# A change to a kernel

A Trainium2 kernel in raw Bass. Each change is traced through the code before it is run; then its result is given, and at the end why.

## The inputs

The reference program's inputs, by name, type and shape:

~~~text
x: float32 [1, 256, 1024]
ctx_4096: float32 [1, 4096, 1024]
L0_xattn_Wq: float32 [1536, 1024]
L0_xattn_Wk: float32 [384, 1024]
L0_xattn_Wv: float32 [384, 1024]
L0_xattn_Wo: float32 [1024, 1536]
L0_attn_w_q: float32 [1024, 1024]
L0_attn_w_k: float32 [1024, 1024]
L0_attn_w_v: float32 [1024, 1024]
L0_attn_w_out: float32 [1024, 1024]
L0_ffn_route_w: float32 [8, 1024]
L0_ffn_A: float32 [8, 16, 1024]
L0_ffn_Bw: float32 [8, 1024, 16]
L1_xattn_Wq: float32 [1024, 1024]
L1_xattn_Wk: float32 [1024, 256]
L1_xattn_Wv: float32 [1024, 256]
L1_xattn_Wo: float32 [1024, 1024]
L1_attn_Wq: float32 [1024, 1024]
L1_attn_Wk: float32 [1024, 256]
L1_attn_Wv: float32 [1024, 256]
L1_attn_Wo: float32 [1024, 1024]
L1_attn_cos: float32 [1024, 32]
L1_attn_sin: float32 [1024, 32]
L1_ffn_rmsnorm_weight: float32 [1024]
L1_ffn_Wg: float32 [2752, 1024]
L1_ffn_Wu: float32 [2752, 1024]
L1_ffn_Wd: float32 [1024, 2752]
~~~

## The kernel

This version passes the check below. Parts that the changes do not touch are left out, as marked.

~~~python
from collections import namedtuple
from contextlib import ExitStack
import numpy as np
import concourse.bass as bass
from concourse import mybir
F32 = mybir.dt.float32
F32R = mybir.dt.float32r
BF16 = mybir.dt.bfloat16
ALU = mybir.AluOpType
ACT = mybir.ActivationFunctionType
AX_X = mybir.AxisListType.X
P = 128
BANK = 512
ROUND = 12582912.0
QMAX = 127.0
T, D, CTX = 256, 1024, 4096
TT, KT = T // P, D // P
FF = 2752
FT = -(-FF // P)
NQ = 2 * FT + KT
H0, KV0, HD0 = 16, 4, 96
G0 = H0 // KV0
KV1, HD1, G1 = 8, 32, 4
# ... lines 24 to 30 stand in the diff
LATENT = """stage_in0 stage_in1 stage_in2 stage_in3 turned xnT_act xnT_dve q_made q_high_set q_split
    w_high_set w_split c_high_set c_split made k_high_set v_high_set bank_read
    k_sent0 k_sent1 k_sent2 v0_sent0 v0_sent1 v1_sent0 v1_sent1 ones_set tops_turned top_high_set tops_split
    tops_placed""".split()
CROSS = """kv_in0 kv_in1 kv_in2 kv_in3 key_ones scored exped low_set weighed raw_set acc_read normed out_high out_split
    wf_in0 wf_in1 inverted shifted rounded group_turned group_copied spilled0 spilled1""".split()
# ... lines 37 to 44 stand in the diff
LORA = "rank_in turned xnT_act xnT_dve routed hidden_turned hiddenT_set lora_made lora_read".split()
class Flag:
    def __init__(self, semaphore):
        self.semaphore, self.total, self.base = semaphore, 0, 0
    def up(self, step=1):
        self.total += step
        return self.semaphore, step
    def at(self, n):
        return self.semaphore, self.base + n
    def now(self):
        return self.semaphore, self.total
def flags(kind, names, semaphores):
    return namedtuple(kind, names)(*[Flag(z) for z in semaphores[:len(names)]])
def follow(kind, names, earlier):
    own = flags(kind, names, [f.semaphore for f in earlier])
    for mine, before in zip(own, earlier):
        mine.total = mine.base = before.total
    return own
# ... lines 63 to 65 left out
        for half in range(2):
# ... lines 67 to 76 left out
    for first in (0, 4):
# ... lines 78 to 80 left out
WO0, WQ_A, WK_A, WV_A, WO_A, WO1, WQ_B, WKV_B, WO_B = 0, 16, 24, 32, 40, 48, 56, 64, 68
ROUTE, LORA_B, WQ1 = 24, 25, 26
def build(nc, a, out):
    pe, act, dve, pool, sp = nc.tensor, nc.scalar, nc.vector, nc.gpsimd, nc.sync
# ... lines 85 to 88 left out
    k1_high = scratch("k1_high", [KV1 * HD1, CTX], F32)
    k1_low = scratch("k1_low", [KV1 * HD1, CTX], F32)
    v0_high = scratch("v0_high", [KV0, P, NS0, VW], F32)
    v0_low = scratch("v0_low", [KV0, P, NS0, VW], F32)
    v1_dram = scratch("v1_dram", [P, CTX // P, V1W], F32)
# ... lines 94 to 96 left out
    with ExitStack() as ctx:
        def sb(stack, name, shape, dtype=F32, side="left"):
            return stack.enter_context(nc.sbuf_tensor(name, shape, dtype, side=side))
        def new(stage, names):
            return [ctx.enter_context(nc.semaphore(f"{stage}_{n}")) for n in names]
        psum = ctx.enter_context(nc.psum_tensor("psum", [P, 8, BANK], F32))
# ... lines 103 to 109 left out
        ident = sb(ctx, "ident", [P, P])
# ... lines 111 to 149 left out
        def dve_layernorm(n, xn):
            dve_moments()
            dve_variance(1e-5)
            r = dve_inverse_root(n)
            for t in range(TT):
                done = dve.tensor_scalar(xn[t], x[:, t, :], moments[:, t, 0:1], r[:, t:t + 1],
                                         ALU.subtract, ALU.mult)
            done.then_inc(*s.xn_set.up())
# ... lines 158 to 184 left out
        def sp_panel(p):
            source, width, k, _ = plan[p]
            if p >= 3:
                if plan[p - 3][3]:
                    sp.wait_ge(*s.unit_split.at(panel_unit(p - 3) + 2))
                elif p - 3 < WQ1:
                    sp.wait_ge(*s.panel_read.at(p - 3 - ROUTE + 1))
                else:
                    sp.wait_ge(*second.q_made.at(4 if p - 3 < WQ1 + 2 else 8))
            sp.dma_start(panel[p % 3][0:k, 0:width], source).then_inc(*panels_in[p % 3].up(16))
# ... lines 195 to 222 left out
        def pe_linear(stationary, u0, halves, banks):
            per = len(stationary) // 2
            for u in range(halves * per):
                k, n = u % per * 2, u // per
                pe_unit(u0 + u, k, stationary, [banks[TT * n + t] for t in range(TT)], u % per == per - 1)
                if u == per - 1:
                    stationary = [(high, low, None) for high, low, _ in stationary]
# ... lines 230 to 240 left out
        def dve_output(u0, per, ahead, upto, banks):
            for u in range(2 * per):
                if u % per == per - 1:
                    dve.wait_ge(*s.unit_read.at(u0 + u + 1))
                    for t in range(TT):
                        dve_add_to_x(u // per, t, banks[TT * (u // per) + t])
                if u0 + u + ahead < upto:
                    dve_split(u0 + u + ahead)
        def dve_invert_row(rows, result, turned, few, read_flag):
            n = rows.shape[-1]
            dve.transpose(turned, rows).then_inc(*read_flag.up())
            dve.wait_ge(*read_flag.now())
            dve.reciprocal(few, turned.rearrange("p (b j) -> p b j", j=32)[:, :, 0]).then_inc(*s.small.up())
            dve.wait_ge(*s.small.now())
            dve.transpose(result, few.unsqueeze(2).broadcast_to([32, n // 32, 32])).then_inc(*s.small.up())
# ... lines 256 to 259 left out
        CH = 256
# ... lines 261 to 266 left out
        def latent_stage():
# ... lines 268 to 295 left out
                def maximum():
                    if pending:
                        steps.append(("max", *pending.pop(0)))
# ... lines 299 to 423 left out
            def scalar_program():
# ... lines 425 to 439 left out
                turn, made = 0, 0
                for n in range(NCH):
# ... lines 442 to 444 left out
                    for what, i, j, k in chunk_steps(n):
# ... lines 446 to 451 left out
                        elif what == "k":
# ... lines 453 to 455 left out
                            act.wait_ge(*b.made.at(made))
                            if n:
                                act.wait_ge(*b.made.at(made_to[n - 1]))
                                act.wait_ge(*k_sent[i].at(K_SENDS[i] * n))
                            act.activation(k_out[i][0][0:m, 0:tiles, :], src, ACT.Copy).then_inc(*b.k_high_set.up())
                        elif what == "vmm" and k == 0:
                            both = turn % 8, (turn + 1) % 8
                            turn += 2
                        elif what == "v":
# ... lines 465 to 471 stand in the diff
                                           psum[:, both[0], 0:KV0 * HD0].rearrange("p (h d) -> p h d", h=KV0),
                                           ACT.Copy).then_inc(*b.v_high_set.up())
                act.wait_ge(*b.tops_turned.at(1))
                act.activation(top_high[:], psum[0:32, 0, 0:P], ACT.Copy).then_inc(*b.top_high_set.up())
            def vector_program():
                nonlocal tops_at
# ... lines 478 to 482 left out
                for i in range(1, KT // 2, 2):
                    dve.wait_ge(*b.turned.at(i + 1))
                    dve.tensor_copy(xnT[:, 2 * i:2 * i + 2, :], bank_pair(i)).then_inc(*b.xnT_dve.up())
                for h in range(H0):
# ... lines 487 to 490 left out
                    if h % 2:
                        i = h // 2
                        w, _ = arrived("w", i)
# ... lines 494 to 499 left out
                turn, made, k_highs, v_highs = 0, 0, 0, 0
                for n in range(NCH):
# ... lines 502 to 505 left out
                    for what, i, j, k in chunk_steps(n):
# ... lines 507 to 518 left out
                        elif what == "k":
# ... lines 520 to 525 left out
                            dve.tensor_tensor(low, src, high.bitcast(F32), ALU.subtract).then_inc(*b.bank_read.up())
                        elif what == "vmm" and k == 0:
                            both = turn % 8, (turn + 1) % 8
                            turn += 2
                        elif what == "v":
# ... lines 531 to 534 left out
                            low_made = dve.tensor_tensor(
                                low, psum[:, both[0], 0:KV0 * HD0].rearrange("p (h d) -> p h d", h=KV0),
                                high.bitcast(F32), ALU.subtract)
                            if latents:
                                low_made.then_inc(*b.bank_read.up())
                                continue
# ... lines 541 to 549 stand in the diff
                dve.wait_ge(*b.top_high_set.at(1))
                dve.tensor_tensor(top_low[:], psum[0:32, 0, 0:P], top_high[:].bitcast(F32),
                                  ALU.subtract).then_inc(*b.tops_split.up())
            def gpsimd_program():
# ... lines 554 to 561 stand in the diff
                    if n >= 4:
                        earlier, e = order[n - 4]
                        if earlier == "q":
                            sp.wait_ge(*b.q_made.at(e + 1))
                        elif earlier == "w":
# ... lines 567 to 569 left out
                    if what == "q":
                        destination, source = staged[n % 4][:, 0:KT * HD0], a["wq0"][i]
                    elif what == "w":
                        destination, source = staged[n % 4][:], a["wkv"][i]
                    else:
                        destination = staged[n % 4][:, 0:4 * CH]
                        source = a["ctxT"][i // 2, :, i % 2 * 4 * CH:(i % 2 + 1) * 4 * CH]
                    sp.dma_start(destination, source).then_inc(*stage_in[n % 4].up(16))
# ... lines 578 to 580 left out
                read = 0
# ... lines 582 to 749 left out
                def soften(n):
                    both = psum[:, 2 * (n % 2):2 * (n % 2) + 2, :].rearrange("p b n -> p (b n)")
                    act.wait_ge(*c.scored.at(n + 1))
                    if n >= 3:
                        act.wait_ge(*c.weighed.at(2 * (n - 2)))
                    if n >= 2:
                        act.wait_ge(*c.low_set.at(n - 1))
                    act.activation(probs_high[n % 3][:], both, ACT.Exp, scale=scale)
                    act.activation(probs[n % 2][:], both, ACT.Exp, scale=scale).then_inc(*c.exped.up())
# ... lines 759 to 792 left out
                def outputs_low(kv):
                    cols = slice(kv * G0 * T, (kv + 1) * G0 * T)
                    dve.wait_ge(*c.out_high.at(kv + 1))
                    dve.tensor_tensor(q_low[0:HD0, cols], raw[:], q_high[0:HD0, cols].bitcast(F32),
                                      ALU.subtract).then_inc(*c.out_split.up())
# ... lines 798 to 966 left out
        def causal_stage(name, f, norm, heads, kv_heads, hd, scale, interleaved, cos_dram, sin_dram, units, ahead, upto,
# ... lines 968 to 1122 left out
                def split(u):
                    if u < upto:
                        act_split(u)
# ... lines 1126 to 1191 left out
            def vector_program():
# ... lines 1193 to 1222 left out
                def split(u):
                    if u < upto:
                        dve_split(u)
# ... lines 1226 to 1281 left out
                for h in range(0, heads + 4, 2):
                    if h < heads:
# ... lines 1284 to 1291 left out
                        tops = top[:, turn].rearrange("p h t -> p (h t)")
# ... lines 1293 to 1307 left out
            def gpsimd_program():
                wait_pool()
                pool.wait_ge(*s.x_added.at(before))
                pool.memset(qz[:], 0.0).then_inc(*f.zeroed.up())
            def sync_program():
                sp.wait_ge(*s.x_added.at(before))
                for dst, src in ((cos[:], cos_dram), (sin[:], sin_dram), (mask, a["mask"])):
                    sp.dma_start(dst, src).then_inc(*f.tables_in.up(16))
                for p in panels:
                    sp_panel(p)
# ... lines 1318 to 1321 left out
            tensor_program()
            phase.close()
# ... lines 1324 to 1333 stand in the diff
            hidden = sb(phase, "hidden_e", [P, TT, E_ * R])
            hiddenT = sb(phase, "hiddenT_e", [P, T])
            width = E_ + E_ * R
            route_w, lora_w = panel[ROUTE % 3], panel[LORA_B % 3]
            before = s.x_added.total
# ... lines 1339 to 1372 left out
            def vector_program():
# ... lines 1374 to 1377 left out
                for t in range(TT):
                    top, first = best[:, t, 0:1], best[:, t, 1:2]
# ... lines 1380 to 1388 left out
                    dve.tensor_reduce(first, ranks, AX_X, ALU.max).then_inc(*s.small.up())
                    dve.wait_ge(*s.small.now())
                    dve.tensor_scalar(weights, ranks, first, top, ALU.is_equal, ALU.mult).then_inc(*s.small.up())
# ... lines 1392 to 1398 left out
                        dve.wait_ge(*(s.panel_read.at(2) if n == 1 and t == 1 else lora.lora_made.at(2 * n + t + 1)))
                        dve_add_to_x(n, t, 4 + 2 * n + t)
# ... lines 1401 to 1406 stand in the diff
            vector_program()
            scalar_program()
# ... lines 1409 to 1500 stand in the diff
                        p = WQ1 + 2 * n + i
                        pe.wait_ge(*panels_in[p % 3].at(16 * (p // 3 + 1)))
# ... lines 1503 to 1563 stand in the diff
                    act.wait_ge(*f.turned.at(i + 1))
                    act.activation(xnT_parts[i // 2][:, i % 2 * 2 * T:(i % 2 + 1) * 2 * T], psum[:, 4 + i, :],
# ... lines 1566 to 1726 stand in the diff
            sync_program()
            vector_program()
# ... lines 1729 to 1746 left out
        def sp_chunk(i):
            n = min(4, FT - 4 * i)
            whole = n if 4 * i + n < FT else n - 1
            for which in range(2):
                first = which * FT + 4 * i
                tile, flag = gate_up[i % 2][:, which, :], chunk_in[i % 2]
# ... lines 1753 to 1986 left out
    P_, KT = 128, 8
# ... lines 1988 to 2032 left out
~~~

## The check

Each version is built for the chip and then run in the instruction-level simulator with its race detector on. The run must end, and the outputs must be finite and agree with the reference within bounds. A version can fail by a data race, a semaphore race, a deadlock, NaN or inf, wrong values, a read of memory that it has not written, or a refusal by the build. The simulator fills memory that was never written with NaN and refuses most reads of bytes that still belong to an earlier tile.

## Change 1, to the kernel above

~~~diff
--- before.py
+++ after.py
@@ -24,7 +24,7 @@
 S0 = CTX + T
 NS0 = S0 // P
 VW = P
-V1W = KV1 // 2 * 3 * HD1
+V1W = KV1 * HD1
 E_, R = 8, 16
 SHARED = """x_in const_in scales_set ident_b_set small variance deviation xn_set
     panel_in0 panel_in1 panel_in2 panel_read unit_high unit_split unit_read x_added x_stats""".split()
@@ -37,8 +37,9 @@
 CAUSAL = """tables_in zeroed turned xnT_high_set xnT_split mask_set rot_read rot_done v_taken
     q_turned placed_act placed_dve k_turned kT_act kT_dve scored topped exped probs_turned moved_act moved_dve
     weighed o_set o_turned o_high_set o_split""".split()
-SECOND = """k_in0 k_in1 v_in key_ones turned xnT_set q_made q_high_set q_low_set q_copied max_made max_read neg_set
-    neg_turned t_high_set t_split tops_in scored exped weighed odd_set acc_read normed o_high_set o_split""".split()
+SECOND = """k_in0 k_in1 rep_in0 rep_in1 rep_in2 rep_in3 q_in0 q_in1 v_in0 v_in1 ones_set turned xnT_set q_made
+    q_high_set q_low_set max_made max_read neg_set neg_turned t_high_set tops_in scored exped added weighed summed
+    upper_set products_read sums_read normed o_high_set o_split""".split()
 FFN = """gain_in scales_turned scales_copied scales_sent scales_in chunk_in0 chunk_in1 down_in x_rounded
     ints_set turned intsT_set made gate_scaled gate_bent up_scaled mixed hid_rounded hid_set hid_turned
     hid_copied product_made product_scaled out_set out_sent""".split()
@@ -465,7 +466,7 @@
                             made += 1
                             act.wait_ge(*b.made.at(made))
                             if n == 0:
-                                act.wait_ge(*b.ones_set.at(6))
+                                act.wait_ge(*b.ones_set.at(4))
                             else:
                                 act.wait_ge(*v0_sent[i].at(32 * n))
                             act.activation(v0_out[i][0][:, :, 0:HD0],
@@ -541,9 +542,7 @@
                             if n:
                                 dve.wait_ge(*v1_sent[i].at(16 * n))
                             dve.tensor_copy(
-                                v1_out[i][:].rearrange("p (q b d) -> p q b d", b=3, d=HD1)[:, :, 0:3:2, :],
-                                psum[:, both[1], 0:KV1 * HD1].rearrange("p (q b d) -> p q b d", b=2, d=HD1)
-                            ).then_inc(*b.bank_read.up())
+                                v1_out[i][:], psum[:, both[1], 0:V1W]).then_inc(*b.bank_read.up())
                 dve.wait_ge(*b.bank_read.now())
                 dve.tensor_reduce(neg_top0[:], top0[:], AX_X, ALU.max, negate=True).then_inc(*s.small.up())
                 tops_at = s.small.total
@@ -554,8 +553,6 @@
                 for high, low in v0_out:
                     pool.memset(high[:, :, HD0:VW].bitcast(F32), 1.0).then_inc(*b.ones_set.up())
                     pool.memset(low[:, :, HD0:VW].bitcast(F32), 0.0).then_inc(*b.ones_set.up())
-                for v in v1_out:
-                    pool.memset(v[:], 1.0).then_inc(*b.ones_set.up())
             def sync_program():
                 def load(n):
                     what, i = order[n]
@@ -1324,10 +1321,39 @@
         causal_stage("d", first_causal, 2, 16, 16, 64, 0.125, True, a["cos_a"], a["sin_a"], (WQ_A, WK_A, WV_A, WO_A), 4,
                      WO1, range(13, 27), lambda: None, lambda: None, lambda: None)
         unit_stack.close()
+        NS1 = CTX // P
+        REP = 1024
+        second = follow("Second", SECOND, [*b, *[Flag(z) for z in new("second", SECOND[len(LATENT):])]])
+        attn1 = ExitStack()
+        probs = sb(attn1, "probs_f", [P, 6, G1 * T])
+        k_rows = [sb(attn1, f"k_rows{i}", [3 * HD1 + 1, CTX], F32R) for i in range(2)]
+        k_four = [sb(attn1, f"k_four{i}", [P, REP], F32R) for i in range(CTX // REP)]
+        v_pair = [sb(attn1, f"v_pair{i}", [P, NS1, 2 * HD1]) for i in range(2)]
+        k_in = (second.k_in0, second.k_in1)
+        rep_in = (second.rep_in0, second.rep_in1, second.rep_in2, second.rep_in3)
+        v_in = (second.v_in0, second.v_in1)
+        def sp_load_keys(kv):
+            rows, k = slice(kv * HD1, (kv + 1) * HD1), k_rows[kv % 2]
+            if kv >= 2:
+                sp.wait_ge(*second.scored.at(2 * NS1 * (kv - 1)))
+            for first, source in ((0, k1_high), (HD1, k1_high), (2 * HD1, k1_low)):
+                sp.dma_start(k[first:first + HD1, :].bitcast(F32), source[rows, :]).then_inc(*k_in[kv % 2].up(16))
+        def sp_load_four(kv, piece):
+            rows, at = slice(kv * HD1, (kv + 1) * HD1), slice(piece * REP, (piece + 1) * REP)
+            if kv:
+                sp.wait_ge(*second.max_made.at(16 * (kv - 1) + 4 * (piece + 1)))
+            for g in range(G1):
+                sp.dma_start(k_four[piece][g * HD1:(g + 1) * HD1, :].bitcast(F32),
+                             k1_high[rows, at]).then_inc(*rep_in[piece].up(16))
+        def sp_load_values(pair):
+            if pair >= 2:
+                sp.wait_ge(*second.weighed.at(NS1 // 2 * 2 * (pair - 1)))
+            sp.dma_start(v_pair[pair % 2][:],
+                         v1_dram[:, :, pair * 2 * HD1:(pair + 1) * 2 * HD1]).then_inc(*v_in[pair % 2].up(16))
         def lora_stage():
             phase = ExitStack()
-            xn = sb(phase, "xn_e", [P, TT, D])
-            xnT = sb(phase, "xnT_e", [P, KT, T])
+            xn = probs[:, 0:2, :]
+            xnT = probs[:, 2:4, :].rearrange("p a (k n) -> p (a k) n", n=T)
             rank = sb(phase, "rank", [P, E_])
             chosen = sb(phase, "chosen", [P, TT, 2, E_])
             best = sb(phase, "best", [P, TT, 2])
@@ -1401,6 +1427,10 @@
             def sync_program():
                 sp.wait_ge(*s.x_added.at(before))
                 sp.dma_start(rank[:], a["rank"]).then_inc(*lora.rank_in.up(16))
+                for piece in range(CTX // REP):
+                    sp_load_four(0, piece)
+                sp_load_keys(0)
+                sp_load_values(0)
                 sp_panel(27)
                 sp_panel(28)
             sync_program()
@@ -1409,92 +1439,119 @@
             tensor_program()
             phase.close()
         lora_stage()
-        NS1 = CTX // P
-        NC1 = CTX // BANK
-        second = follow("Second", SECOND, b)
         def second_stage():
             f = second
-            phase = ExitStack()
-            q_rows = sb(phase, "q_rows", [3 * HD1 + 2, KV1, G1 * T], F32R)
-            k_rows = [sb(phase, f"k_rows{i}", [3 * HD1 + 2, CTX], F32R) for i in range(2)]
-            v_all = sb(phase, "v_all", [P, NS1, V1W])
-            probs = [sb(phase, f"probs_f{i}", [P, G1 * T]) for i in range(4)]
+            phase = attn1
+            q_nat_high = sb(phase, "q_nat_high", [P, KV1, T], F32R)
+            q_nat_low = sb(phase, "q_nat_low", [P, KV1, T], F32R)
+            q_rows = [sb(phase, f"q_rows{i}", [3 * HD1 + 1, G1 * T], F32R) for i in range(2)]
+            added = [sb(phase, f"added{i}", [P, G1 * T]) for i in range(4)]
+            ones = sb(phase, "ones_f", [P, HD1])
             odd = sb(phase, "odd_f", [2 * HD1, G1 * T])
-            inverse = sb(phase, "inverse_f", [2 * HD1, G1 * T])
+            inverse = sb(phase, "inverse_f", [2 * HD1, BANK])
             sums = sb(phase, "sums_f", [HD1, BANK])
             few = sb(phase, "few_f", [HD1, BANK // 32])
-            top1 = sb(phase, "top1", [P, G1 * TT, NC1])
+            top1 = sb(phase, "top1", [P, G1, TT, CTX // BANK])
             neg_top1 = sb(phase, "neg_top1", [P, G1 * TT])
             t_high = sb(phase, "t_high", [G1 * TT, P], F32R)
-            t_low = sb(phase, "t_low", [G1 * TT, P], F32R)
             oT_high = sb(phase, "oT_high_f", [P, KV1, T], F32R)
             oT_low = sb(phase, "oT_low_f", [P, KV1, T], F32R)
             unit_tiles["fg"] = [[sb(unit_stack, f"panel_fg{i}{part}", [P, 2 * BANK], F32R, "right") for part in "hl"]
                                 for i in range(2)]
-            k_in = (f.k_in0, f.k_in1)
-            xn_parts, xnT_parts = probs[0:2], probs[2:4]
+            q_in = (f.q_in0, f.q_in1)
+            xn_parts = [probs[:, t, :] for t in range(TT)]
+            xnT_parts = [probs[:, 2 + i, :] for i in range(2)]
             before = s.x_added.total
-            JOBS = G1 * TT * NC1
             scale = float(HD1 ** -0.5)
+            PRODUCTS, SUMS, MAXIMA = 2, 3, 4
             PAIRS = KV1 * NS1 // 2
-            first_pair, last_pair = 2, NS1 // 2 - 4
-            spread = last_pair - first_pair + 1
-            ahead_from = PAIRS - NS1 // 4
-            def beside(pair, i):
-                some = [m for m in range(JOBS) if first_pair + m * spread // JOBS == pair]
-                return some[i * len(some) // 4:(i + 1) * len(some) // 4]
+            PER = NS1 // 2
+            QUADS = 16
+            ahead_from = PAIRS - 8
+            def quads_by(pair):
+                return min(QUADS * KV1, pair + QUADS + 2 + (pair >= 4) + (pair >= 8))
+            def quad_of(n):
+                return n // QUADS, n % QUADS // TT, n % TT
             def tensor_program():
-                made = 0
-                def maximum(kv, m):
-                    nonlocal made
-                    rows, chunk = divmod(m, NC1)
-                    bank = 6 + m % 2
-                    if m == 0:
-                        pe.wait_ge(*k_in[kv % 2].at(48 * (kv // 2 + 1)))
-                        pe.wait_ge(*f.q_low_set.at(4 * kv + 4))
-                        pe.wait_ge(*f.q_copied.at(kv + 1))
+                quads = 0
+                def maxima():
+                    nonlocal quads
+                    kv, chunk, t = quad_of(quads)
+                    piece, at = chunk * BANK // REP, chunk * BANK % REP
+                    if chunk % (REP // BANK) == 0 and t == 0:
+                        pe.wait_ge(*rep_in[piece].at(64 * (kv + 1)))
+                    if quads % QUADS == 0:
+                        pe.wait_ge(*f.q_high_set.at(kv + 1))
                         if kv:
-                            pe.wait_ge(*f.t_split.at(kv))
-                    if made >= 2:
-                        pe.wait_ge(*f.max_read.at(made - 1))
-                    pe.matmul(psum[:, bank, :], q_rows[0:3 * HD1, kv, rows * P:(rows + 1) * P],
-                              k_rows[kv % 2][0:3 * HD1, chunk * BANK:(chunk + 1) * BANK], start=True,
-                              stop=True).then_inc(*f.max_made.up())
-                    made += 1
-                def place_rows(kv):
+                            pe.wait_ge(*f.t_high_set.at(kv))
+                    if quads:
+                        pe.wait_ge(*f.max_read.at(quads))
+                    for g in range(G1):
+                        rows = slice(g * HD1, (g + 1) * HD1)
+                        done = pe.matmul(psum[:, MAXIMA + g, :], q_nat_high[rows, kv, t * P:(t + 1) * P],
+                                         k_four[piece][rows, at:at + BANK], start=True, stop=True)
+                    done.then_inc(*f.max_made.up())
+                    quads += 1
+                def turn_tops(kv):
                     pe.wait_ge(*f.neg_set.at(kv + 1))
-                    pe.transpose(psum[0:G1 * TT, 6, 0:P], neg_top1[:], ident[:]).then_inc(*f.neg_turned.up())
+                    pe.transpose(psum[0:G1 * TT, MAXIMA, 0:P], neg_top1[:], ident[:]).then_inc(*f.neg_turned.up())
                 def scores(n):
                     kv, sn = divmod(n, NS1)
                     if sn == 0:
-                        pe.wait_ge(*f.tops_in.at(32 * (kv + 1)))
-                        if kv == 0:
-                            pe.wait_ge(*f.key_ones.at(2))
-                    if n >= 2:
-                        pe.wait_ge(*f.exped.at(n - 1))
+                        pe.wait_ge(*k_in[kv % 2].at(48 * (kv // 2 + 1)))
+                        pe.wait_ge(*q_in[kv % 2].at(192 * (kv // 2 + 1)))
+                        pe.wait_ge(*f.tops_in.at(16 * (kv + 1)))
                     for half in range(2):
-                        done = pe.matmul(psum[:, 2 * (n % 2) + half, :], k_rows[kv % 2][:, sn * P:(sn + 1) * P],
-                                         q_rows[:, kv, half * BANK:(half + 1) * BANK], start=True, stop=True)
-                    done.then_inc(*f.scored.up())
-                def weigh(n, half):
-                    kv, sn = divmod(n, NS1)
-                    if half == 0:
-                        pe.wait_ge(*f.exped.at(n + 2))
-                    if n == 0 and half == 0:
-                        pe.wait_ge(*f.v_in.at(16))
-                    if sn == 0 and kv:
-                        pe.wait_ge(*f.acc_read.at(2 * kv - 1 + half))
-                    for i in range(2):
-                        col = kv // 2 * 3 * HD1 + kv % 2 * HD1
-                        done = pe.matmul(psum[i * 64:(i + 1) * 64, 4 + half, :], v_all[:, sn + i, col:col + 2 * HD1],
-                                         probs[(n + i) % 4][:, half * BANK:(half + 1) * BANK],
-                                         start=sn == 0, stop=sn == NS1 - 2)
+                        block = 2 * n + half
+                        if block >= 2:
+                            pe.wait_ge(*f.exped.at(block - 1))
+                        pe.matmul(psum[:, half, :], k_rows[kv % 2][:, sn * P:(sn + 1) * P],
+                                  q_rows[kv % 2][:, half * BANK:(half + 1) * BANK], start=True,
+                                  stop=True).then_inc(*f.scored.up())
+                def weigh(pair):
+                    kv, p = divmod(pair, PER)
+                    pe.wait_ge(*f.exped.at(4 * pair + 4))
+                    if p == 0:
+                        if kv % 2 == 0:
+                            pe.wait_ge(*v_in[kv // 2 % 2].at(16 * (kv // 4 + 1)))
+                        if kv:
+                            pe.wait_ge(*f.products_read.at(kv))
+                    for e in range(2):
+                        value = v_pair[kv // 2 % 2][:, 2 * p + e, kv % 2 * HD1:(kv % 2 + 1) * HD1]
+                        for half in range(2):
+                            row = (2 * e + half) * HD1
+                            done = pe.matmul(psum[row:row + HD1, PRODUCTS, :], value,
+                                             probs[:, (2 * pair + e) % 6, half * BANK:(half + 1) * BANK],
+                                             start=p == 0, stop=p == PER - 1)
                     done.then_inc(*f.weighed.up())
+                def sum_up(n, part):
+                    first, last = n % (PER // 2) == 0, n % (PER // 2) == PER // 2 - 1
+                    at = part * T
+                    if part == 0:
+                        pe.wait_ge(*f.added.at(2 * n + 2))
+                    if first and part == 0 and n:
+                        pe.wait_ge(*f.sums_read.at(n // (PER // 2)))
+                    for e in range(2):
+                        for half in range(2):
+                            row = (2 * e + half) * HD1
+                            done = pe.matmul(psum[row:row + HD1, SUMS, at:at + T], ones[:],
+                                             added[(2 * n + e) % 4][:, half * BANK + at:half * BANK + at + T],
+                                             start=first and part == 0, stop=last,
+                                             skip_group_check=True)
+                    done.then_inc(*f.summed.up())
+                def sum_tiles(pair):
+                    pe.wait_ge(*f.exped.at(4 * pair + 4))
+                    for e in range(2):
+                        for half in range(2):
+                            row = (2 * e + half) * HD1
+                            done = pe.matmul(psum[row:row + HD1, SUMS, :], ones[:],
+                                             probs[:, (2 * pair + e) % 6, half * BANK:(half + 1) * BANK],
+                                             start=False, stop=pair == PAIRS - 1, skip_group_check=True)
+                    done.then_inc(*f.summed.up())
                 pe.wait_ge(*s.xn_set.at(4))
                 for i in range(KT // 2):
                     pe_turn(lambda t, ks: xn_parts[t][:, ks], 4 + i, i, f.turned)
                 pe.wait_ge(*f.xnT_set.at(4))
-                m = 0
                 for n in range(2):
                     both = [panel[(WQ1 + 2 * n + i) % 3] for i in range(2)]
                     for i in range(2):
@@ -1503,61 +1560,69 @@
                     for col in range(4):
                         kv = 4 * n + col
                         if n:
-                            pe.wait_ge(*f.q_low_set.at(4 * kv - 12))
+                            pe.wait_ge(*f.q_low_set.at(kv - 3))
                         for k in range(KT):
-                            if kv > 0 and m < JOBS:
-                                maximum(0, m)
-                                m += 1
+                            if kv and k % 4 == 2:
+                                maxima()
                             at = k % 4 * BANK + col * P
                             done = pe.matmul(psum[:, col, 0:T], both[k // 4][:, at:at + P],
                                              xnT_parts[k // 4][:, k % 4 * T:(k % 4 + 1) * T], start=k == 0,
                                              stop=k == KT - 1)
                         done.then_inc(*f.q_made.up())
-                while m < JOBS:
-                    maximum(0, m)
-                    m += 1
-                place_rows(0)
-                pe.wait_ge(*f.q_low_set.at(32))
+                while quads < QUADS:
+                    maxima()
+                turn_tops(0)
+                maxima()
+                pe.wait_ge(*f.q_low_set.at(KV1))
+                pe.wait_ge(*f.ones_set.at(3))
                 scores(0)
                 scores(1)
                 for pair in range(PAIRS):
-                    n = 2 * pair
-                    kv, sn = divmod(n, NS1)
-                    more = kv + 1 < KV1
-                    last = n + 2 == 2 * PAIRS
-                    for i in range(2 if last else 4):
-                        if more:
-                            for m in beside(sn // 2, i):
-                                maximum(kv + 1, m)
-                        if last:
-                            weigh(n, i)
-                        elif i < 2:
-                            scores(n + 2 + i)
-                        else:
-                            weigh(n, i - 2)
-                        if i == 2 and more and sn // 2 == last_pair + 1:
-                            place_rows(kv + 1)
+                    kv, p = divmod(pair, PER)
+                    if pair + 1 < PAIRS:
+                        scores(2 * pair + 2)
+                    weigh(pair)
+                    if pair + 1 < PAIRS:
+                        scores(2 * pair + 3)
+                    if p == 13 and kv + 1 < KV1:
+                        turn_tops(kv + 1)
+                    while quads < quads_by(pair):
+                        maxima()
+                    if pair >= 2:
+                        sum_up(pair // 2 - 1, pair % 2)
+                sum_tiles(PAIRS - 2)
+                sum_tiles(PAIRS - 1)
                 oT = [(oT_high[:, kv, :], oT_low[:, kv, :], f.o_split.at(4 * kv + 4)) for kv in range(KV1)]
-                pe.wait_ge(*f.exped.at(2 * PAIRS))
-                pe_linear(oT, WO1, 2, (0, 1, 2, 3))
+                pe.wait_ge(*f.exped.at(4 * PAIRS))
+                pe_linear(oT, WO1, 2, (0, 1, 4, 5))
             def scalar_program():
                 def tops(kv):
                     act.wait_ge(*f.neg_turned.at(kv + 1))
                     if kv:
-                        act.wait_ge(*f.tops_in.at(32 * kv))
-                    act.activation(t_high[:], psum[0:G1 * TT, 6, 0:P], ACT.Copy).then_inc(*f.t_high_set.up())
+                        act.wait_ge(*f.tops_in.at(16 * kv))
+                    act.activation(t_high[:], psum[0:G1 * TT, MAXIMA, 0:P], ACT.Copy).then_inc(*f.t_high_set.up())
                 def soften(n):
-                    act.wait_ge(*f.scored.at(n + 1))
-                    if n >= 4:
-                        act.wait_ge(*f.weighed.at(2 * (n // 2) - 2))
-                    act.activation(probs[n % 4][:],
-                                   psum[:, 2 * (n % 2):2 * (n % 2) + 2, :].rearrange("p b n -> p (b n)"),
-                                   ACT.Exp, scale=scale).then_inc(*f.exped.up())
+                    if n >= 6:
+                        act.wait_ge(*f.weighed.at(n // 2 - 2))
+                        act.wait_ge(*f.added.at(n // 2 - 2))
+                    for half in range(2):
+                        act.wait_ge(*f.scored.at(2 * n + half + 1))
+                        act.activation(probs[:, n % 6, half * BANK:(half + 1) * BANK], psum[:, half, :], ACT.Exp,
+                                       scale=scale).then_inc(*f.exped.up())
+                def upper(kv, bank):
+                    at = (bank - PRODUCTS) * BANK
+                    if bank == PRODUCTS:
+                        act.wait_ge(*f.weighed.at(PER * (kv + 1)))
+                        if kv:
+                            act.wait_ge(*f.normed.at(4 * kv))
+                    else:
+                        act.wait_ge(*f.summed.at(PER * (kv + 1)))
+                    act.activation(odd[:, at:at + BANK], psum[64:128, bank, :], ACT.Copy).then_inc(*f.upper_set.up())
                 def outputs(kv, half):
-                    vr = slice(kv % 2 * HD1, kv % 2 * HD1 + HD1)
                     for g in (2 * half, 2 * half + 1):
                         act.wait_ge(*f.normed.at(4 * kv + g + 1))
-                        act.activation(oT_high[g * HD1:(g + 1) * HD1, kv, :], inverse[vr, g * T:(g + 1) * T],
+                        act.activation(oT_high[g * HD1:(g + 1) * HD1, kv, :],
+                                       inverse[half * HD1:(half + 1) * HD1, g % 2 * T:(g % 2 + 1) * T],
                                        ACT.Copy).then_inc(*f.o_high_set.up())
                 act_deviation(4)
                 for i in range(KT // 2):
@@ -1566,161 +1631,152 @@
                                    ACT.Copy).then_inc(*f.xnT_set.up())
                 for kv in range(KV1):
                     act.wait_ge(*f.q_made.at(kv + 1))
-                    for g in range(G1):
-                        act.activation(q_rows[0:HD1, kv, g * T:(g + 1) * T], psum[g * HD1:(g + 1) * HD1, kv % 4, 0:T],
-                                       ACT.Copy).then_inc(*f.q_high_set.up())
+                    act.activation(q_nat_high[:, kv, :], psum[:, kv % 4, 0:T], ACT.Copy).then_inc(*f.q_high_set.up())
                 tops(0)
                 soften(0)
                 soften(1)
                 unit = WO1
                 for pair in range(PAIRS):
-                    n = 2 * pair
-                    kv, sn = divmod(n, NS1)
-                    if n + 2 < 2 * PAIRS:
-                        soften(n + 2)
-                        soften(n + 3)
-                    for half in range(2):
-                        if sn == NS1 - 2:
-                            cols = slice(half * BANK, (half + 1) * BANK)
-                            act.wait_ge(*f.weighed.at(n + half + 1))
-                            if kv:
-                                act.wait_ge(*f.o_split.at(4 * kv - 2 + 2 * half))
-                            act.activation(odd[:, cols], psum[64:128, 4 + half, :], ACT.Copy).then_inc(*f.odd_set.up())
-                        elif half == 0 and kv + 1 < KV1 and sn // 2 == last_pair + 1:
-                            tops(kv + 1)
-                    if kv and sn in (2, 4):
-                        outputs(kv - 1, sn // 2 - 1)
+                    kv, p = divmod(pair, PER)
+                    if pair + 1 < PAIRS:
+                        soften(2 * pair + 2)
+                    if p == PER - 1:
+                        upper(kv, PRODUCTS)
+                    if kv and p == 2:
+                        upper(kv - 1, SUMS)
+                    if pair + 1 < PAIRS:
+                        soften(2 * pair + 3)
+                    if p == 13 and kv + 1 < KV1:
+                        tops(kv + 1)
+                    if kv and p in (5, 6):
+                        outputs(kv - 1, p - 5)
                     if pair >= ahead_from and unit < WO1 + 2:
                         if unit == WO1:
                             act.wait_ge(*s.unit_read.at(WO1))
                         act_split(unit)
                         unit += 1
+                upper(KV1 - 1, SUMS)
                 outputs(KV1 - 1, 0)
                 outputs(KV1 - 1, 1)
                 act_output(WO1, KT // 2, 2, WQ_B + 2)
             def vector_program():
-                read = 0
-                def maximum(kv, m):
-                    nonlocal read
-                    rows, chunk = divmod(m, NC1)
-                    read += 1
-                    dve.wait_ge(*f.max_made.at(read))
-                    dve.tensor_reduce(top1[:, rows, chunk:chunk + 1], psum[:, 6 + m % 2, :], AX_X,
+                quads = 0
+                def maxima():
+                    nonlocal quads
+                    kv, chunk, t = quad_of(quads)
+                    quads += 1
+                    dve.wait_ge(*f.max_made.at(quads))
+                    dve.tensor_reduce(top1[:, :, t, chunk], psum[:, MAXIMA:MAXIMA + G1, :], AX_X,
                                       ALU.max).then_inc(*f.max_read.up())
-                def place_maxima(kv):
-                    dve.wait_ge(*f.max_read.now())
-                    if kv:
-                        dve.wait_ge(*f.neg_turned.at(kv))
-                    dve.tensor_reduce(neg_top1[:], top1[:], AX_X, ALU.max, negate=True).then_inc(*f.neg_set.up())
-                def place_low(kv):
-                    dve.wait_ge(*f.t_high_set.at(kv + 1))
-                    if kv:
-                        dve.wait_ge(*f.tops_in.at(32 * kv))
-                    dve.tensor_tensor(t_low[:], psum[0:G1 * TT, 6, 0:P], t_high[:].bitcast(F32),
-                                      ALU.subtract).then_inc(*f.t_split.up())
-                def take_sum(kv, half):
-                    cols = slice(half * BANK, (half + 1) * BANK)
-                    dve.wait_ge(*f.odd_set.at(2 * kv + half + 1))
-                    dve.tensor_tensor(odd[:, cols], psum[0:64, 4 + half, :], odd[:, cols],
-                                      ALU.add).then_inc(*f.acc_read.up())
+                    if quads % QUADS == 0:
+                        dve.wait_ge(*f.max_read.now())
+                        if kv:
+                            dve.wait_ge(*f.neg_turned.at(kv))
+                        dve.tensor_reduce(neg_top1[:], top1[:].rearrange("p g t c -> p (g t) c"), AX_X, ALU.max,
+                                          negate=True).then_inc(*f.neg_set.up())
+                def total(kv, bank, flag):
+                    at = slice((bank - PRODUCTS) * BANK, (bank - PRODUCTS + 1) * BANK)
+                    dve.wait_ge(*f.upper_set.at(2 * kv + bank - PRODUCTS + 1))
+                    dve.tensor_tensor(odd[:, at], psum[0:64, bank, :], odd[:, at], ALU.add).then_inc(*flag.up())
                 def normalise(kv, half):
-                    cols = slice(half * BANK, (half + 1) * BANK)
-                    vr = slice(kv % 2 * HD1, kv % 2 * HD1 + HD1)
-                    sr = slice(HD1 - kv % 2 * HD1, 2 * HD1 - kv % 2 * HD1)
-                    dve.wait_ge(*f.acc_read.at(2 * kv + half + 1))
+                    rows = slice(half * HD1, (half + 1) * HD1)
+                    dve.wait_ge(*f.sums_read.at(kv + 1))
                     dve.wait_ge(*s.small.now())
-                    dve_invert_row(odd[sr, cols], inverse[vr, cols], sums[:], few[:], s.small)
+                    dve_invert_row(odd[rows, BANK:2 * BANK], inverse[rows, :], sums[:], few[:], s.small)
                     dve.wait_ge(*s.small.now())
-                    for g in (2 * half, 2 * half + 1):
-                        at = slice(g * T, (g + 1) * T)
-                        dve.tensor_tensor(inverse[vr, at], odd[vr, at], inverse[vr, at],
+                    for i in range(2):
+                        at = slice(i * T, (i + 1) * T)
+                        dve.tensor_tensor(inverse[rows, at], odd[rows, at], inverse[rows, at],
                                           ALU.mult).then_inc(*f.normed.up())
                 def outputs_low(kv, half):
-                    vr = slice(kv % 2 * HD1, kv % 2 * HD1 + HD1)
                     for g in (2 * half, 2 * half + 1):
                         rows = slice(g * HD1, (g + 1) * HD1)
                         dve.wait_ge(*f.o_high_set.at(4 * kv + g + 1))
-                        dve.tensor_tensor(oT_low[rows, kv, :], inverse[vr, g * T:(g + 1) * T],
+                        dve.tensor_tensor(oT_low[rows, kv, :],
+                                          inverse[half * HD1:(half + 1) * HD1, g % 2 * T:(g % 2 + 1) * T],
                                           oT_high[rows, kv, :].bitcast(F32), ALU.subtract).then_inc(*f.o_split.up())
-                dve_layernorm(4, [z[:] for z in xn_parts])
-                m = 0
+                dve_layernorm(4, xn_parts)
                 for kv in range(KV1):
-                    if kv > 0:
-                        for _ in range(min(KT, JOBS - m)):
-                            maximum(0, m)
-                            m += 1
-                    for g in range(G1):
-                        cols = slice(g * T, (g + 1) * T)
-                        dve.wait_ge(*f.q_high_set.at(4 * kv + g + 1))
-                        dve.tensor_tensor(q_rows[HD1:2 * HD1, kv, cols], psum[g * HD1:(g + 1) * HD1, kv % 4, 0:T],
-                                          q_rows[0:HD1, kv, cols].bitcast(F32), ALU.subtract).then_inc(*f.q_low_set.up())
-                while m < JOBS:
-                    maximum(0, m)
-                    m += 1
-                place_maxima(0)
-                place_low(0)
+                    for _ in range(2 if kv else 0):
+                        maxima()
+                    dve.wait_ge(*f.q_high_set.at(kv + 1))
+                    dve.tensor_tensor(q_nat_low[:, kv, :], psum[:, kv % 4, 0:T], q_nat_high[:, kv, :].bitcast(F32),
+                                      ALU.subtract).then_inc(*f.q_low_set.up())
+                while quads < QUADS + 1:
+                    maxima()
                 unit = WO1
                 for pair in range(PAIRS):
-                    n = 2 * pair
-                    kv, sn = divmod(n, NS1)
-                    more = kv + 1 < KV1
-                    for i in range(4 if n + 2 < 2 * PAIRS else 2):
-                        if more:
-                            for m in beside(sn // 2, i):
-                                maximum(kv + 1, m)
-                        if i >= 2 and sn == NS1 - 2:
-                            take_sum(kv, i - 2)
-                        elif i == 2 and more and sn // 2 == last_pair + 1:
-                            place_low(kv + 1)
-                    if n + 2 == 2 * PAIRS:
-                        take_sum(kv, 0)
-                        take_sum(kv, 1)
-                    if more and sn // 2 == last_pair:
-                        place_maxima(kv + 1)
-                    if kv and sn in (4, 6):
-                        outputs_low(kv - 1, sn // 2 - 2)
-                    if kv and sn in (0, 2):
-                        normalise(kv - 1, sn // 2)
+                    kv, p = divmod(pair, PER)
+                    if p == PER - 1:
+                        total(kv, PRODUCTS, f.products_read)
+                    if kv and p == 2:
+                        total(kv - 1, SUMS, f.sums_read)
+                    while quads < quads_by(pair):
+                        maxima()
+                    if kv and p in (3, 4):
+                        normalise(kv - 1, p - 3)
+                    if kv and p in (5, 6):
+                        outputs_low(kv - 1, p - 5)
                     if pair >= ahead_from and unit < WO1 + 2:
                         dve_split(unit)
                         unit += 1
+                total(KV1 - 1, SUMS, f.sums_read)
                 normalise(KV1 - 1, 0)
                 normalise(KV1 - 1, 1)
                 outputs_low(KV1 - 1, 0)
                 outputs_low(KV1 - 1, 1)
-                dve_output(WO1, KT // 2, 2, WQ_B + 2, (0, 1, 2, 3))
+                dve_output(WO1, KT // 2, 2, WQ_B + 2, (0, 1, 4, 5))
             def gpsimd_program():
                 pool.wait_ge(*s.x_added.at(before))
+                pool.memset(ones[:], 1.0).then_inc(*f.ones_set.up())
                 for k in k_rows:
-                    pool.memset(k[3 * HD1:3 * HD1 + 2, :].bitcast(F32), 1.0).then_inc(*f.key_ones.up())
-                for kv in range(KV1):
-                    pool.wait_ge(*f.q_high_set.at(4 * kv + 4))
-                    pool.tensor_copy(q_rows[2 * HD1:3 * HD1, kv, :], q_rows[0:HD1, kv, :]).then_inc(*f.q_copied.up())
+                    pool.wait_ge(*f.ones_set.now())
+                    pool.memset(k[3 * HD1:3 * HD1 + 1, :].bitcast(F32), 1.0).then_inc(*f.ones_set.up())
+                for pair in range(PAIRS - 2):
+                    n = 2 * pair
+                    pool.wait_ge(*f.exped.at(4 * pair + 4))
+                    if pair >= 4:
+                        pool.wait_ge(*f.summed.at(2 * ((pair - 4) // 2) + 2))
+                    pool.tensor_tensor(added[pair % 4][:], probs[:, n % 6, :], probs[:, (n + 1) % 6, :],
+                                       ALU.add).then_inc(*f.added.up())
             def sync_program():
-                def load_keys(kv):
-                    rows, k = slice(kv * HD1, (kv + 1) * HD1), k_rows[kv % 2]
+                def load_queries(kv):
+                    q = q_rows[kv % 2]
+                    sp.wait_ge(*f.q_low_set.at(kv + 1))
                     if kv >= 2:
-                        sp.wait_ge(*f.weighed.at(NS1 * (kv - 1)))
-                    for first, source in ((0, k1_high), (HD1, k1_high), (2 * HD1, k1_low)):
-                        sp.dma_start(k[first:first + HD1, :].bitcast(F32), source[rows, :]).then_inc(*k_in[kv % 2].up(16))
-                def place_rows(kv):
-                    sp.wait_ge(*f.t_split.at(kv + 1))
-                    for r, top in ((0, t_high), (1, t_low)):
-                        row = 3 * HD1 + r
-                        sp.dma_start(q_rows[row:row + 1, kv, :].bitcast(F32).rearrange("o (r n) -> o r n", n=P),
-                                     top[:].bitcast(F32)).then_inc(*f.tops_in.up(16))
-                sp.wait_ge(*s.x_added.at(before))
-                load_keys(0)
-                load_keys(1)
-                sp.dma_start(v_all[:], v1_dram).then_inc(*f.v_in.up(16))
-                for p in range(29, 33):
-                    sp_panel(p)
-                place_rows(0)
-                for kv in range(KV1):
-                    if kv + 1 < KV1:
-                        place_rows(kv + 1)
+                        sp.wait_ge(*f.scored.at(2 * NS1 * (kv - 1)))
+                    for g in range(G1):
+                        rows, at = slice(g * HD1, (g + 1) * HD1), slice(g * T, (g + 1) * T)
+                        for first, source in ((0, q_nat_high), (HD1, q_nat_low), (2 * HD1, q_nat_high)):
+                            sp.dma_start(q[first:first + HD1, at].bitcast(F32),
+                                         source[rows, kv, :].bitcast(F32)).then_inc(*q_in[kv % 2].up(16))
+                def place_tops(kv):
+                    sp.wait_ge(*f.t_high_set.at(kv + 1))
+                    sp.dma_start(q_rows[kv % 2][3 * HD1:3 * HD1 + 1, :].bitcast(F32).rearrange("o (r n) -> o r n", n=P),
+                                 t_high[:].bitcast(F32)).then_inc(*f.tops_in.up(16))
+                load_queries(0)
+                sp_load_keys(1)
+                sp_load_values(1)
+                sp_panel(29)
+                load_queries(1)
+                sp_panel(30)
+                sp_load_four(1, 0)
+                sp_load_four(1, 1)
+                sp_panel(31)
+                sp_panel(32)
+                sp_load_four(1, 2)
+                sp_load_four(1, 3)
+                place_tops(0)
+                for kv in range(KV1 - 1):
+                    if kv:
+                        load_queries(kv + 1)
+                        sp_load_keys(kv + 1)
+                        if kv % 2 == 0 and kv // 2 + 1 < KV1 // 2:
+                            sp_load_values(kv // 2 + 1)
                     if kv + 2 < KV1:
-                        load_keys(kv + 2)
+                        for piece in range(CTX // REP):
+                            sp_load_four(kv + 2, piece)
+                    place_tops(kv + 1)
                 for p in range(33, 38):
                     sp_panel(p)
             gpsimd_program()
~~~

### Trace

1. Hunks in order.
   - `V1W` 384 → 256; `SECOND` renamed, 33 flags.
   - Latent: `ones_set` wait 6 → 4, one plain `v1_out` copy, the Pool memsets of `v1_out` removed.
   - `second` and `attn1` are created before `lora_stage`: `probs` (6 slots), `k_rows`, `k_four`, `v_pair`, three SP loaders.
   - Lora: `xn`, `xnT` become views of `probs`; SP starts the loads for kv 0.
   - Second stage: scores in banks 0–1, products in 2, sums in 3, maxima in 4–7; Pool adds tile pairs; new SP order; output banks (0, 1, 4, 5).

2. Flags. `LATENT` has 30 names, `SECOND` 33, so `SECOND[len(LATENT):]` adds `normed o_high_set o_split`. `follow` sets base and total from `b`; the three new ones start at 0. Does creating it before lora change a base? The old `second` took its bases from `b` after lora with the same formula, and lora's own code raises flags of `lora` and `s`, none of `b`, so the bases are the same. No mismatch.

3. Latent. Two (high, low) pairs give 4 Pool increments, matching `at(4)`. The DVE copy writes 256 columns from `psum[:, both[1], 0:V1W]`, so no byte of `v1_out` needs the removed memset. The allocation of `v1_out` and its send are left out. `v1_dram[:, :, pair * 64:...]` ends at 256 for pair 3.

4. Space per partition, KiB. Removed: q_rows 32, k_rows 32, v_all 48, probs 16, inverse 4, t_low 0.5. Added: probs 24, k_rows 32, k_four 16, v_pair 16, q_nat 16, q_rows 8, added 16, ones 0.125, inverse 2. That is 132.5 against 130.1, so second shrinks. Lora holds the 88 of the first group plus its small tiles, less than second.

5. Can the early loads overwrite live causal tiles? Lora's SP first does `sp.wait_ge(*s.x_added.at(before))`, the end of causal's output additions, which follow its matmuls. `rearrange("p a (k n) -> p (a k) n")` has strides 1024 and 256 with k = 4, so it merges into eight rows of 256. Second's layernorm rewrites slots 0–1 on DVE after DVE's own lora additions, which waited for the PE.

6. Queries and maxima. At kv ≥ 1 PE runs `maxima()` at k = 2 and 6: 14 quads by kv 7, then to 16, then one more, 17. DVE takes 2 per kv from kv 1, then up to `QUADS + 1` = 17. Query banks 0–3 are disjoint from maxima banks 4–7. Each quad waits `max_read.at(quads)`; its four matmuls use row tiles 0, 32, 64, 96 into four different banks. The Trainium skill's PSUM page forbids different row tiles in one bank at once; here the banks differ.

7. SP start-up. Panel 29 waits q_made 4, needing panels 26 and 27 only; panel 28 came in lora. `sp_load_four(1, 0)` waits max_made 4 (chunks 0–1, two t), and 6 quads precede q_made 4. `(1, 1)` waits 8, reached during kv 4 with panels 28 and 29 loaded. Pieces 2 and 3 wait 12 and 16, reached before `turn_tops(0)`. Quad 16 then waits rep_in 128, `q_high_set` 2, `t_high_set` 1, all supplied without it. No cycle.

8. Query rows: high, low, high against keys high, high, low, and row 96 holds -max against 1.0. Twelve DMAs × 16 = 192 matches `q_in`. `load_queries` waits q_low_set, which follows q_high_set. Pool's key memset at partition 96 is disjoint from the DMA rows 0–95, and `ones_set.at(3)` orders it before scores. Dropping t_low changes the shift equally in numerator and denominator.

9. Steady state, pair 18 (kv 1, p 2). `soften(38)` uses slot 2, last held by tile 32 of pair 16, and waits weighed 17 and added 17: both cover pair 16. Score blocks 76 and 77 wait exped 75 and 76, the previous user of each bank. `weigh(18)` waits exped 76, tiles 0–37. Pool pair 18 waits summed 16, n = 0–7, pairs 0–15, which frees slot 18 % 4 = 2 last used by pair 14.

10. Sums. Does part 1 with `start=False` add to old data? At n % 8 == 0 part 0 issues a start in all four quadrants. The Trainium skill (PSUM page) says a `first_mm` clears the bits of the whole bank on the quadrants written, so part 1 overwrites columns 256–511. At n = 8 PE waits sums_read 1; n = 7 part 1 ended at pair 17, ACT copies and DVE adds at pair 18 before any dependence on that sum. At the end n = 62 ends at pair 127 with 126 increments, and two `sum_tiles` make 128, matching `PER * 8`. Pool stops at pair 125, exactly where these take over.

11. Products. The four outputs are column tiles at 0, 32, 64, 96 of bank 2, disjoint partitions of one row tile set, each started once at p = 0. At p = 15 PE weighs before `scores(2 * pair + 3)`, ACT does `upper` between its softens, DVE totals, and pair 16 waits products_read 1. `upper(kv, PRODUCTS)` waits normed 4·kv, so normalise has finished with both halves of `odd`; the later SUMS copy inherits that on ACT.

12. Tops. `quads_by(12)` = 12 + 18 + 2 = 32, so kv 1 is complete before `turn_tops(1)` at pair 13. `neg_set` follows the last max_read, so bank 4 is free. ACT `tops(1)` waits tops_in 16 before rewriting `t_high`; quad 32 waits t_high_set 2. Scores of kv 1 start at pair 15 with tops_in 32. Last quad: pair 108; `turn_tops(7)`: pair 109.

13. SP loop. kv 0 refills pieces for kv 2 at max_made 20–32, then places tops 1. kv 1 waits scored 64 for q_rows[0] and k_rows[0], then max_made 36–48 (48 at pair 28), before quad 48 at pair 29. kv 2 waits weighed 32 for v_pair[0], met at pair 31; kv 3 scores begin at pair 47. kv 4 loads the last values. Each refill follows the consumer's wait on the earlier count, so no semaphore wait can be met by other increments.

14. Normalise. `odd[rows, 512:1024]`, `odd[rows, at]` and `inverse[rows, at]` share quadrant `half`. Every row of a sum quadrant is identical, so column 0 after the block transpose is the sum. `outputs_low` reads `inverse` at quadrant half and `oT_high` at quadrant g. The Trainium skill's VectorE page warns of hangs for two SBUF inputs in different quadrants and of a compiler refusal; the removed code also paired quadrants 0 or 32 with g * 32, and those pairings met the same build. Each following one waits o_high_set; whether the simulator models that hang is not shown. A small residue remains.

15. Output banks 0 and 1 follow exped 512; 4 and 5 follow DVE's last maxima through neg_set, and ACT's read of bank 4 through tops_in 128. Banks 2 and 3 are not written.

16. Weighing: no fault found. The riskiest new access is the split sums in bank 3; `start=first and part == 0` with `sums_read` closes it. Residue: lines left out, including lora's use of the views and `v1_out`'s shape. The forecast is a pass.

Verdict before the run: it passes the check (chance of passing: 82 in 100).

### Result

The version passed the check. It also gave the right result on a Trainium2 chip.

## Why change 1 passed

A near version failed with a data race:

~~~text
RaceCondition: Serialization hazard (Pool instruction with Q7 core 6 writing SBUF partitions 96-111 then Pool instruction with Q7 core 0 writing SBUF partitions 96-111): the earlier instruction is Pool instruction #120 and engine Pool is only synchronized with Pool instructions through #119 when the current instruction issues; two Q7 cores both reading, or both writing, the same 16 SBUF partitions at the same time can corrupt data and hang the Pool engine (seen on trn2 hardware). Make the Pool engine wait for the earlier instruction's completion before it issues the current one.
Earlier instruction:
[cut]
~~~

From that version to this one:

~~~diff
--- before.py
+++ after.py
@@ -1537,5 +1537,6 @@
                             done = pe.matmul(psum[row:row + HD1, SUMS, at:at + T], ones[:],
                                              added[(2 * n + e) % 4][:, half * BANK + at:half * BANK + at + T],
-                                             start=first, stop=last, skip_group_check=True)
+                                             start=first and part == 0, stop=last,
+                                             skip_group_check=True)
                     done.then_inc(*f.summed.up())
                 def sum_tiles(pair):
@@ -1730,4 +1731,5 @@
                 pool.memset(ones[:], 1.0).then_inc(*f.ones_set.up())
                 for k in k_rows:
+                    pool.wait_ge(*f.ones_set.now())
                     pool.memset(k[3 * HD1:3 * HD1 + 1, :].bitcast(F32), 1.0).then_inc(*f.ones_set.up())
                 for pair in range(PAIRS - 2):
~~~

The easiest place to break is three Pool memsets in a row. `pool.memset(ones[:], 1.0)` starts at partition 0 and covers 128 partitions, so core 6 writes 96-111. `pool.memset(k[3 * HD1:3 * HD1 + 1, :].bitcast(F32), 1.0)` starts at partition 96. Q7 cores are counted from the operand's start, so core 0 writes there. The tiles differ, but two cores then write the same 16 partitions.

The rule comes from the message: the Pool engine must wait for the earlier instruction's completion. The Trainium skill's GPSIMD page supports it, since consecutive Pool instructions are no barrier between cores. `pool.wait_ge(*f.ones_set.now())` supplies that wait, at one and then two above the flag's base. The first is the one that separates core 6 from core 0; the second key memset starts at partition 96 again and so uses core 0 again.

The near version lacked it. Its message names core 6 then core 0 on partitions 96-111; the instructions themselves are cut from it. The added wait is the only Pool line that differs, and the memsets it separates are the `ones` memset, whose core 6 writes those partitions, and the key memsets, whose core 0 does.

The other line that differs, `start=first and part == 0`, is on the PE and has no part in this message. With `start=first`, part 1 of the first group would clear the written bits of part 0's columns in the same bank and quadrants, so the next group's part 0 would overwrite that sum. The run shown stopped at the race and does not test that fault; step 10 of the trace covers it.

The later return to 128-partition operands is also ordered. The first `pool.tensor_tensor` waits `f.exped.at(4 * pair + 4)`; those exponentials need scores, and the PE issued `pe.wait_ge(*f.ones_set.at(3))` before them.

The trace in hindsight. The forecast was right, but the trace did not test the place where the near version failed. Step 8 checked the key memset only against the DMA rows and the scores; it never set it beside the `ones` memset on Pool. Steps 9 to 13 carry the pass: slots, sums, products, maxima and loads recount correctly.



Step 3 left the shape of `v1_out` to unprinted lines; steps 2, 4 and 5 lean partly on unprinted lora or causal code. Step 14 left a quadrant-hang doubt open; the right result on the chip settles it for that run, as the simulator pass alone would not.

To carry over. When a change issues Pool compute instructions back to back with different start partitions, count the Q7 cores from each operand's start.
